# A change to a kernel

A Trainium2 kernel in raw Bass. Each change is traced through the code before it is run; then its result is given, and at the end why.

## The inputs

From the reference program:

~~~python
kernel_name = 'mk_lm_tower_d2_tok_ids256_r4_93718d'
~~~

The reference program's inputs, by name, type and shape:

~~~text
x: int32 [32, 512]
L0_tok_freq_bands: float32 [32]
L0_tok_w1: float32 [64, 128]
L0_tok_b1: float32 [128]
L0_tok_gamma: float32 [128]
L0_tok_beta: float32 [128]
L0_tok_w2: float32 [128, 64]
L0_tok_b2: float32 [64]
L0_attn_w_qkv: float32 [64, 192]
L0_attn_b_qkv: float32 [192]
L0_attn_w_proj: float32 [64, 64]
L0_attn_b_proj: float32 [64]
L0_ffn_router_w: float32 [8, 64]
L0_ffn_w1: float32 [8, 64, 64]
L0_ffn_b1: float32 [8, 64]
L0_ffn_w2: float32 [8, 64, 64]
L0_ffn_b2: float32 [8, 64]
L1_attn_Wqkv: float32 [64, 192]
L1_attn_bqkv: float32 [192]
L1_ffn_Wr: float32 [64, 8]
L1_ffn_br: float32 [8]
L1_ffn_W1: float32 [8, 64, 64]
L1_ffn_b1: float32 [8, 64]
L1_ffn_g1: float32 [8, 64]
L1_ffn_be1: float32 [8, 64]
L1_ffn_m1: float32 [8, 64]
L1_ffn_v1: float32 [8, 64]
L1_ffn_W2: float32 [8, 64, 64]
L1_ffn_b2: float32 [8, 64]
L1_ffn_g2: float32 [8, 64]
L1_ffn_be2: float32 [8, 64]
L1_ffn_m2: float32 [8, 64]
L1_ffn_v2: float32 [8, 64]
L1_ffn_Wo: float32 [8, 64, 64]
L1_ffn_bo: float32 [8, 64]
~~~

## The kernel

This version passes the check below. Parts that the changes do not touch are left out, as marked.

~~~python
from contextlib import ExitStack
import numpy as np
import concourse.bass as bass
from concourse import mybir
F32 = mybir.dt.float32
F32R = mybir.dt.float32r
BF16 = mybir.dt.bfloat16
I32 = mybir.dt.int32
ALU = mybir.AluOpType
ACT = mybir.ActivationFunctionType
AX = mybir.AxisListType.X
NB, T, D = 32, 512, 64
NP = NB // 2
HID = 2 * D
NF = D // 2
NE = 8
EP = NE // 2
NH, DH = 8, 8
HL = NH // 2
ROUTES = 32
KW, DIL = 31, 2
TG = T // DIL
QT = 32
NT = TG // QT
WIN = 64
LN_EPS = 1e-5
BN_EPS = 1e-3
NEG = -1.0e30
# ... lines 29 to 35 stand in the diff
_at = 0
for _name, _n in CONST_PARTS:
    CONST_AT[_name] = (_at, _n)
    _at += _n
CONST_COLS = _at
FIRST_CONST = CONST_AT["center"][0]
def constants():
    c = {}
# ... lines 44 to 50 stand in the diff
    c["dft"] = dft.reshape(4, 128, 2 * NF).transpose(1, 0, 2).reshape(128, -1)
    step = np.float32(2.0 * np.pi / T)
    shift = (step * np.arange(T, dtype=np.float32)[None, :]) * np.arange(NF, dtype=np.float32)[:, None]
    shift = shift.astype(np.float64)
    c["shift"] = np.concatenate([np.cos(shift), np.sin(shift)] * 2, 0)
    k, q = np.arange(128)[:, None], np.arange(128)[None, :]
    c["decay"] = np.where(q >= k, np.power(float(np.float32(ALPHA)), np.maximum(q - k, 0)), 0.0) / np.sqrt(D)
    c["chunk_q"] = np.broadcast_to(np.power(float(np.float32(ALPHA)), q + 1) / np.sqrt(D), (128, 128))
    c["chunk_k"] = np.power(float(np.float32(ALPHA)), 127 - k)
    mask = np.full((4, QT, WIN), NEG)
    for kind, tile in enumerate((0, 1, 2, NT - 1)):
        for r in range(QT):
            first = min(max(tile * QT + r - KW // 2, 0), TG - KW) - window_start(tile)
            mask[kind, r, first:first + KW] = 0.0
    c["winmask"] = np.tile(mask.transpose(1, 0, 2).reshape(QT, -1), (4, 1))
    c["headmask"] = np.kron(np.ones((4, 1)), np.kron(np.eye(HL), np.ones((DH, 1))))
    v = np.zeros((128, 18))
    v[:WIN, 0:8] = v[WIN:2 * WIN, 8:16] = 1.0
    v[:WIN, 16] = v[WIN:2 * WIN, 17] = 1.0
    c["vmask"] = v
    c["rank"] = np.broadcast_to(np.arange(NE, 0, -1), (128, NE))
    pick = np.zeros((4, ROUTES, EP, 128))
    for e in range(NE):
        pick[:, [e, NE + e], e // 2, (e % 2) * 64:(e % 2) * 64 + 64] = 1.0
    c["pick"] = pick.reshape(128, -1)
    parts = np.zeros((4, ROUTES, 2))
    parts[:, 0:2 * NE, 0] = parts[:, 2 * NE:3 * NE, 1] = 1.0
    c["moe_b2"] = parts.reshape(128, 2)
    return np.ascontiguousarray(np.concatenate([c[n] for n, _ in CONST_PARTS], 1).astype(np.float32))
class Buffers:
    pass
def allocate(nc, ctx):
    s = Buffers()
    def sb(name, shape, dt=F32):
        return ctx.enter_context(nc.sbuf_tensor(name, shape, dt))
    s.const = sb("const", [128, CONST_COLS])
    s.h = sb("h", [128, NP, T])
    s.z = sb("z", [128, NB, T])
    s.pick = sb("pick_r", [128, EP, 128], F32R)
    s.winmask = sb("winmask_b", [128, 4, HL, WIN], BF16)
    s.ident_b = sb("ident_b", [128, 128], BF16)
    s.shift = sb("shift_r", [128, T], F32R)
    s.w1s = sb("tok_w1s", [128, HID])
    s.phase = sb("tok_phase", [128, NB])
    s.tok_bias = sb("tok_bias", [128, NB])
    s.tok_w2 = sb("tok_w2", [128, D])
    s.a0_wqk = sb("a0_wqk", [128, 2, 128])
# ... lines 98 to 112 left out
    s.f1_w = s.z[:, NP:NP + EP, :]
    s.f1_r = s.z[:, NP + EP, :]
    s.feat = sb("feat", [128, T])
    s.bn_diag = s.feat[:].rearrange("p (e n) -> p e n", e=EP)
    s.raw = sb("raw", [128, 128 + EP * D + 3 * (NE + EP)])
    at = 0
    def part(*shape):
        nonlocal at
        n = int(np.prod(shape))
# ... lines 122 to 126 left out
    s.loaded = ctx.enter_context(nc.semaphore("loaded"))
    s.bn_ready = ctx.enter_context(nc.semaphore("bn_ready"))
    s.eps = sb("eps", [128, 1])
# ... lines 130 to 141 left out
def const(s, name, rows=128):
    at, n = CONST_AT[name]
    return s.const[0:rows, at:at + n]
# ... lines 145 to 150 left out
def later_loads(s, a):
    experts = lambda t, e: t.rearrange("p (e d) -> p e d", e=e)
    loads = []
    for e2 in range(2):
        n = 64 * e2
        hf = slice(n, n + 64)
# ... lines 157 to 187 left out
def prepare(nc, s, a):
    with ExitStack() as ctx:
        def sb(name, shape, dt=F32):
            return ctx.enter_context(nc.sbuf_tensor(name, shape, dt))
        def sem(name):
            return ctx.enter_context(nc.semaphore(name))
        x_in = sb("x_in", [NB, T], I32)
        signal = sb("signal", [NB, T])
        signal_t = sb("signal_t", [128, 4, NB])
        spec = sb("spec", [NB, 2, NF])
        spec_sq = sb("spec_sq", [NB, 2, NF])
        power = sb("power", [NB, NF])
        is_zero = sb("is_zero", [NB, NF])
        mag = sb("mag", [NB, NF])
        inv = sb("inv", [NB, NF])
        sincos = sb("sincos", [NB, 4, NF])
        mag_t = sb("mag_t", [NF + 1, NB])
        w1m = sb("w1m", [NF + 1, HID])
        rowsum = sb("rowsum", [128, 2])
        ps = [ctx.enter_context(nc.psum_tensor(f"prep_ps{n}", [128, 512], F32)) for n in range(5)]
# ... lines 208 to 210 left out
        block = ctx.enter_context(nc.Block())
        w1 = a["L0_tok_w1"]
        SIGNAL, SIGNAL_T, POWER, SINCOS, MAG_T = 1, 11, 17, 22, 24
        w1_loads = [(w1m[0:NF, :], w1[0:NF, :]), (w1m[NF:NF + 1, :], a["L0_tok_b1"].rearrange("(p n) -> p n", p=1))]
        w1_loads += [(s.w1s[32 * n:32 * n + 32, :], w1[NF:D, :]) for n in range(4)]
        w1_loads += [(s.cols[0:NF, COLS["freq"]:COLS["freq"] + 1], column(a["L0_tok_freq_bands"]))]
# ... lines 217 to 231 left out
        def _(sc):
            sc.dma_start(s.const[:, 0:FIRST_CONST], a["const"][:, 0:FIRST_CONST]).then_inc(const_loaded, 16)
# ... lines 234 to 242 left out
        def _(te):
            te.wait_ge(const_loaded, 16)
            te.wait_ge(dve, SIGNAL)
            for c in range(4):
                nc.tensor.transpose(ps[0][:, c * NB:(c + 1) * NB], signal[:, c * 128:(c + 1) * 128],
                                    const(s, "ident", NB)[:, 0:NB]).then_inc(pe, 1)
            te.wait_ge(dve, SIGNAL_T)
            dft = const(s, "dft").rearrange("p (c n) -> p c n", c=4)
# ... lines 251 to 254 left out
            nc.tensor.transpose(ps[2][:, 0:NB], sincos[:].rearrange("p a b -> p (a b)"),
                                const(s, "ident", NB)[:, 0:NB]).then_inc(pe, 1)
            nc.tensor.transpose(ps[3][0:NF, 0:NB], mag[:], const(s, "ident", NB)[:, 0:NB]).then_inc(pe, 1)
            te.wait_ge(dve, MAG_T)
            nc.tensor.matmul(ps[4][:, 0:NB], w1m[:], mag_t[:], start=True, stop=True).then_inc(pe, 1)
# ... lines 260 to 293 left out
            step(v.tensor_copy(s.shift[:], const(s, "shift")))
# ... lines 295 to 307 left out
            step(v.tensor_tensor(s.shift[up, :], const(s, "shift")[up, :], s.shift[up, :].bitcast(F32), ALU.subtract))
# ... lines 309 to 336 left out
    step(p.tensor_copy(s.ident_b[:], const(s, "ident")))
# ... lines 338 to 347 left out
def done(n):
    return n + (1 + CREDITS)
def give_credits(eng, *semaphores):
    for sem in semaphores:
        eng.sem_inc(sem, CREDITS)
def row(t, n):
    return t[:, bass.ds(n, 1), :].rearrange("p a b -> p (a b)")
class Step:
# ... lines 356 to 359 left out
    def of(self, size):
        return self.turn * (self.unroll // size) + self.offset // size
def staggered(eng, count, unroll, *stages):
    most = max(lead for lead, _ in stages)
    for n in range(-most, 0):
        for lead, stage in stages:
            if n + lead >= 0:
                stage(Step(0, n + lead, unroll))
    last = max(1, -(-most // unroll))
    turns = count // unroll - last
    with eng.Fori(0, turns) as turn:
        for k in range(unroll):
            for lead, stage in stages:
                stage(Step(turn, k + lead, unroll))
    for k in range(last * unroll):
        for lead, stage in stages:
            if k + lead < last * unroll:
                stage(Step(turns, k + lead, unroll))
def unrolled(count, unroll, *stages):
    most = max(lead for lead, _ in stages)
    for n in range(-most, count):
        for lead, stage in stages:
            if 0 <= n + lead < count:
                stage(Step((n + lead) // unroll, (n + lead) % unroll, unroll))
def pool_copy(nc, s, out, in_):
    ones = s.one[:] if len(in_.shape) == 2 else s.one[:].unsqueeze(2)
    return nc.gpsimd.tensor_tensor(out, in_, ones.broadcast_to(in_.shape), ALU.mult)
def spectral_norm(nc, s, a):
    with ExitStack() as ctx:
        def sb(name, shape, dt=F32):
            return [ctx.enter_context(nc.sbuf_tensor(f"sn_{name}{k}", shape, dt)) for k in range(4)]
        def ps(name):
            return [ctx.enter_context(nc.psum_tensor(f"sn_{name}{k}", [128, T], F32)) for k in range(4)]
        def sem(name):
            return ctx.enter_context(nc.semaphore("sn_" + name))
        loads = later_loads(s, a)
        wh, wl = sb("wh", [128, HID], F32R), sb("wl", [128, HID], F32R)
        sq, ln, rstd = sb("sq", [128, T]), sb("ln", [128, T]), sb("rstd", [128, T])
        hid, var = ps("hid"), ps("var")
        s_wh, s_wl, s_hid, s_sq, s_var, s_ln, s_rstd, s_z = [sem(x) for x in ("wh", "wl", "hid", "sq", "var", "ln", "rstd", "z")]
        block = ctx.enter_context(nc.Block())
        @block.gpsimd
        def _(pool):
            give_credits(pool, s_wh)
            def weights(at):
# ... lines 405 to 408 left out
                nc.gpsimd.tensor_tensor(wh[k][:], s.w1s[:], phase.broadcast_to([128, HID]), ALU.mult).then_inc(s_wh, 1)
            staggered(nc.gpsimd, NB, 4, (0, weights))
# ... lines 411 to 418 left out
        def _(te):
            give_credits(te, s_hid, s_var)
            def hidden(at):
                n, k = at.n, at.k
                te.wait_ge(s_wl, done(n))
                te.wait_ge(s_z, done(n - 4))
                nc.tensor.matmul(hid[k][:], wh[k][:], s.shift[:], start=True, stop=False)
                nc.tensor.matmul(hid[k][:], wl[k][:], s.shift[:], start=False, stop=True).then_inc(s_hid, 1)
            def variance(at):
                n, k = at.n, at.k
                te.wait_ge(s_sq, done(n))
                te.wait_ge(s_ln, done(n - 4))
                nc.tensor.matmul(var[k][:], const(s, "mean128"), sq[k][:], start=True, stop=True).then_inc(s_var, 1)
            staggered(nc.tensor, NB, 4, (2, variance), (4, hidden))
        @block.scalar
        def _(sc):
            sc.preload_act_table_set("natural_log_exp_and_others")
            give_credits(sc, s_sq, s_ln, s_rstd)
            def squares(at):
                n, k = at.n, at.k
                sc.wait_ge(s_hid, done(n))
                sc.wait_ge(s_var, done(n - 4))
                nc.scalar.activation(sq[k][:], hid[k][:], ACT.Square, bias=s.tok_bias[:, bass.ds(n, 1)]).then_inc(s_sq, 1)
            def logarithm(at):
                n, k = at.n, at.k
                sc.wait_ge(s_var, done(n))
                sc.wait_ge(s_rstd, done(n - 4))
                nc.scalar.activation(ln[k][:], var[k][:], ACT.Ln, bias=s.eps[:]).then_inc(s_ln, 1)
            def root(at):
                n, k = at.n, at.k
                sc.wait_ge(s_ln, done(n))
                sc.wait_ge(s_z, done(n - 4))
                nc.scalar.activation(rstd[k][:], ln[k][:], ACT.Exp, scale=-0.5).then_inc(s_rstd, 1)
            staggered(nc.scalar, NB, 4, (0, root), (1, logarithm), (3, squares))
            sc.wait_ge(s.bn_ready, 2)
            nc.scalar.activation(s.bn_scale, s.bn_var, ACT.Ln).then_inc(s.bn_ready, 1)
            sc.wait_ge(s.bn_ready, 3)
            nc.scalar.activation(s.bn_scale, s.bn_scale, ACT.Exp, scale=-0.5).then_inc(s.bn_ready, 1)
        @block.vector
        def _(ve):
            give_credits(ve, s_z, s_wl)
            def low(at):
# ... lines 461 to 463 left out
                nc.vector.scalar_tensor_tensor(out=wl[k][:], in0=s.w1s[:], scalar=s.phase[:, bass.ds(n, 1)], in1=wh[k][:].bitcast(F32),
                                               op0=ALU.mult, op1=ALU.subtract).then_inc(s_wl, 1)
            def normalise(at):
                n, k = at.n, at.k
                ve.wait_ge(s_rstd, done(n))
                nc.vector.scalar_tensor_tensor(out=row(s.z, n), in0=hid[k][:], scalar=s.tok_bias[:, bass.ds(n, 1)],
                                               in1=rstd[k][:], op0=ALU.add, op1=ALU.mult).then_inc(s_z, 1)
            staggered(nc.vector, NB, 4, (4, low), (0, normalise))
def tokenizer_output(nc, s):
    with ExitStack() as ctx:
        g = [ctx.enter_context(nc.sbuf_tensor(f"to_g{k}", [128, 2, T], F32)) for k in range(4)]
        y = [ctx.enter_context(nc.psum_tensor(f"to_y{k}", [128, T], F32)) for k in range(4)]
        p_scale, p_bias = [ctx.enter_context(nc.psum_tensor("to_" + x, [128, 512], F32)) for x in ("scale", "bias")]
        s_g, s_y, s_h, s_derived, s_last, s_scaled = [ctx.enter_context(nc.semaphore("to_" + x)) for x in ("g", "y", "h", "derived", "last", "scaled")]
        block = ctx.enter_context(nc.Block())
        @block.scalar
        def _(sc):
            give_credits(sc, s_g)
            def gelu(at):
                sc.wait_ge(s_y, done(at.n - 4))
                nc.scalar.activation(g[at.k][:], s.z[:, bass.ds(at.n * 2, 2), :], ACT.Gelu, scale=col(s, "gamma"),
                                     bias=col(s, "beta")).then_inc(s_g, 1)
            staggered(nc.scalar, NP, 4, (0, gelu))
        @block.gpsimd
        def _(pool):
            n = [0]
            def step(ins):
                ins.then_inc(s_derived, 1)
                n[0] += 1
                pool.wait_ge(s_derived, n[0])
            derive_weights(nc, s, step)
        @block.tensor
        def _(te):
            give_credits(te, s_y)
            def product(at):
                te.wait_ge(s_g, done(at.n))
                te.wait_ge(s_h, done(at.n - 4))
                nc.tensor.matmul(y[at.k][0:64, :], s.tok_w2[:], g[at.k][:, 0, :], start=True, stop=True)
                nc.tensor.matmul(y[at.k][64:128, :], s.tok_w2[:], g[at.k][:, 1, :], start=True, stop=True).then_inc(s_y, 1)
            staggered(nc.tensor, NP, 4, (0, product))
            nc.tensor.matmul(p_bias[:, 0:1], s.a0_wp[:], col(s, "a0_bv"), start=True, stop=True).then_inc(s_last, 1)
            te.wait_ge(s_derived, BN_DIAG)
            nc.tensor.matmul(p_scale[:], const(s, "mean128"), s.feat[:], start=True, stop=True).then_inc(s_last, 1)
        @block.vector
        def _(ve):
            give_credits(ve, s_h)
            def bias(at):
                ve.wait_ge(s_y, done(at.n))
                nc.vector.tensor_scalar(row(s.h, at.n), y[at.k][:], col(s, "tok_b2"), None, ALU.add).then_inc(s_h, 1)
            staggered(nc.vector, NP, 4, (0, bias))
            ve.wait_ge(s_last, 1)
            nc.vector.tensor_tensor(col(s, "a0_bp"), p_bias[:, 0:1], col(s, "a0_bp"), ALU.add)
            ve.wait_ge(s_last, 2)
            w2 = s.f1_w2[:].rearrange("p a b -> p (a b)")
            nc.vector.scalar_tensor_tensor(out=w2, in0=p_scale[:], scalar=float(HID), in1=w2, op0=ALU.mult, op1=ALU.mult)
            nc.vector.memset(s.feat[:], 0.0).then_inc(s_scaled, 1)
            ve.wait_ge(s_scaled, 1)
def window_buffers(nc, ctx):
# ... lines 522 to 569 stand in the diff
                for t in windows:
                    nc.gpsimd.memset(t[:], 0.0).then_inc(s_feat, 1)
                pool.wait_ge(s_feat, 2)
                for t in windows:
                    sums = t[:, :, :, :, 16:18].rearrange("p a b c d -> p (a b c) d")
                    nc.gpsimd.tensor_tensor(sums, sums, const(s, "vmask")[:, 16:18].unsqueeze(1).broadcast_to([128, 2 * NT * NH, 2]), ALU.add)\
                        .then_inc(s_feat, 1)
                pool.wait_ge(s_feat, 4)
            if features:
                give_credits(pool, s_feat)
                def add(at):
                    pool.wait_ge(s_z, done(at.n))
                    pool.wait_ge(s_feat, done(at.n - 1))
                    nc.gpsimd.tensor_tensor(s.feat[:], s.feat[:], row(s.z, at.n), ALU.add).then_inc(s_feat, 1)
                staggered(nc.gpsimd, NP, 4, (0, add))
def neighbourhood_attention(nc, s, v):
    with ExitStack() as ctx:
        def sb(name, shape, dt=F32, n=2):
            return [ctx.enter_context(nc.sbuf_tensor(f"na_{name}{k}", shape, dt)) for k in range(n)]
        def ps(name, shape, n=1):
            return [ctx.enter_context(nc.psum_tensor(f"na_{name}{k}", shape, F32)) for k in range(n)]
        def sem(name):
            return ctx.enter_context(nc.semaphore("na_" + name))
        TURNS = 2 * NP
        GROUPS = 2 * 2 * HL
        kblk = [s.z[:, NP + HL * k:NP + HL * k + HL, :].rearrange("p h (two t) -> p h two t", two=2) for k in range(2)]
        q, kk = sb("q", [128, 2, TG]), sb("k", [128, 2, TG])
        e, et, rowmax = sb("e", [128, GROUPS, WIN]), sb("et", [128, GROUPS // 2, 128]), sb("rowmax", [128, GROUPS])
        rden = sb("rden", [128, GROUPS, 2], n=1)[0]
        on, ot = sb("on", [128, 2, 2, 2, D]), sb("ot", [128, 2, TG])
        p_s = ps("ps", [128, 2, 2, HL * WIN], 2)
        p_t, p_o, p_m = ps("pt", [128, GROUPS // 2, 128])[0], ps("po", [128, 512])[0], ps("pm", [128, 512])[0]
        s_q, s_qd, s_k, s_kd, s_blk, s_v, s_vd, s_score, s_max, s_diff, s_e, s_et, s_etd, s_o, s_rden, s_on, s_ot, s_otd, s_out, s_h = [
            sem(x) for x in ("q", "qd", "k", "kd", "blk", "v", "vd", "score", "max", "diff", "e", "et", "etd", "o", "rden", "on", "ot", "otd", "out", "h")]
        block = ctx.enter_context(nc.Block())
        @block.gpsimd
        def _(pool):
            give_credits(pool, s_blk)
            def keys_by_head(at):
                if at.k == 0:
                    j = at.of(2)
                    pool.wait_ge(s_kd, done(j))
                    pool.wait_ge(s_score, done(2 * j - 3))
                    for h in range(HL):
                        ins = nc.gpsimd.tensor_tensor(kblk[j % 2][:, h, :, :], kk[j % 2][:],
                                                      const(s, "headmask")[:, h:h + 1].unsqueeze(2).broadcast_to([128, 2, TG]), ALU.mult)
                    ins.then_inc(s_blk, 1)
            unrolled(TURNS, 2, (0, keys_by_head))
        @block.tensor
        def _(te):
            give_credits(te, s_q, s_k, s_v, s_score, s_et, s_o, s_ot, s_out)
            def keys(at):
                if at.k == 0:
                    j = at.of(2)
                    te.wait_ge(s_vd, done(2 * j - 2))
                    te.wait_ge(s_otd, done(j - 3))
                    nc.tensor.matmul(p_m[:], s.a0_wqk[:, 1, :], row(s.z, j), start=True, stop=True).then_inc(s_k, 1)
            def queries(at):
                if at.k == 1:
                    j = at.of(2)
                    te.wait_ge(s_kd, done(j))
                    te.wait_ge(s_h, done(j - 3))
                    nc.tensor.matmul(p_m[:], s.a0_wqk[:, 0, :], row(s.z, j), start=True, stop=True).then_inc(s_q, 1)
# ... lines 633 to 638 left out
            def window_values(at):
                j, par = at.of(2), at.k
# ... lines 641 to 644 left out
                else:
                    te.wait_ge(s_qd, done(min(j + 1, NP - 1)))
                    te.wait_ge(s_h, done(j - 2))
                by_head = s.a0_wv[:].rearrange("p (x c d) -> p c x d", c=2, d=DH)
                for t in range(NT):
                    first = par + DIL * window_start(t)
                    window = row(s.z, j)[:, first:first + DIL * (WIN - 1) + 1:DIL]
                    for c in range(2):
                        mm = nc.tensor.matmul(p_m[WIN * c:WIN * c + WIN, 64 * t:64 * t + 64], window, by_head[:, c],
                                              start=True, stop=True, skip_group_check=True)
                mm.then_inc(s_v, 1)
            def turn(at):
                if at.k == 1:
                    j = at.of(2)
# ... lines 659 to 661 left out
                    for par in range(2):
                        for half in range(2):
                            mm = nc.tensor.transpose(p_m[:, par * TG + half * 128:par * TG + half * 128 + 128],
                                                     on[j % 2][:, par, half, :, :].rearrange("p b d -> p (b d)"), const(s, "ident"))
                    mm.then_inc(s_ot, 1)
            def project(at):
                if at.k == 1:
                    j = at.of(2)
                    te.wait_ge(s_otd, done(j))
                    te.wait_ge(s_kd, done(min(j + 3, NP - 1)))
                    te.wait_ge(s_vd, done(min(2 * j + 4, TURNS - 1)))
                    nc.tensor.matmul(p_m[:], s.a0_wp[:], ot[j % 2][:].rearrange("p a b -> p (a b)"), start=True, stop=True).then_inc(s_out, 1)
            def scores(at):
                j, par = at.of(2), at.k
# ... lines 676 to 680 left out
                for _, c, b, f in tiles[:16]:
                    r = slice(32 * (2 * b + f), 32 * (2 * b + f) + 32)
                    kind = (0, 1, 1, 2)[c]
                    nc.tensor.matmul(p_s[b][QT * c:QT * c + QT, f, :, :], s.ident_b[r, r], s.winmask[r, kind:kind + 2, :, :],
                                     start=True, stop=False, skip_group_check=True)
                for half, c, b, f in tiles:
                    r = slice(32 * (2 * b + f), 32 * (2 * b + f) + 32)
                    t = 4 * half + c
                    w = window_start(t)
                    mm = nc.tensor.matmul(p_s[b][QT * c:QT * c + QT, f, half, :], q[j % 2][r, par, t * QT:t * QT + QT],
                                          kblk[j % 2][r, :, par, w:w + WIN], start=False, stop=True, skip_group_check=True)
                mm.then_inc(s_score, 1)
            def transposes(b):
                def stage(at):
                    te.wait_ge(s_e, done(2 * at.n + b))
                    te.wait_ge(s_etd, done(2 * at.n + b - 1))
                    for c in range(GROUPS // 2):
                        mm = nc.tensor.transpose(p_t[:, c, :], e[b][:, 2 * c:2 * c + 2, :].rearrange("p h w -> p (h w)"), const(s, "ident"))
                    mm.then_inc(s_et, 1)
                return stage
            def values(b):
                def stage(at):
                    j, par = at.of(2), at.k
# ... lines 704 to 707 left out
                    for f in range(2):
                        for half in range(2):
                            for c2 in range(2):
                                hp = 2 * f + c2
                                at_col = ((half * 2 + b) * HL + hp) * 18
                                for t in range(4):
                                    mm = nc.tensor.matmul(p_o[QT * t:QT * t + QT, at_col:at_col + 18],
                                                          et[b][:, (f * 2 + half) * 2 + c2, QT * t:QT * t + QT],
                                                          v[j % 2][:, par * NT + 4 * half + t, b, hp, :], start=True, stop=True, skip_group_check=True)
                    mm.then_inc(s_o, 1)
                return stage
            unrolled(TURNS, 2, (3, scores), (3, even_values), (5, queries),
# ... lines 720 to 722 left out
        def _(sc):
            sc.preload_act_table_set("natural_log_exp_and_others")
            give_credits(sc, s_qd, s_kd, s_vd, s_e, s_etd, s_otd)
            def fetch_queries(at):
                if at.k == 1:
                    j = at.of(2)
                    sc.wait_ge(s_q, done(j))
                    sc.wait_ge(s_score, done(2 * j - 3))
                    nc.scalar.activation(q[j % 2][:], p_m[:].rearrange("p (t two) -> p two t", two=2), ACT.Identity, bias=col(s, "a0_bq")).then_inc(s_qd, 1)
            def fetch_keys(at):
                if at.k == 0:
                    j = at.of(2)
                    sc.wait_ge(s_k, done(j))
                    sc.wait_ge(s_blk, done(j - 2))
                    nc.scalar.activation(kk[j % 2][:], p_m[:].rearrange("p (t two) -> p two t", two=2), ACT.Identity, bias=col(s, "a0_bk")).then_inc(s_kd, 1)
# ... lines 738 to 752 left out
            def exponential(b):
                def stage(at):
                    sc.wait_ge(s_diff, done(2 * at.n + b))
                    nc.scalar.activation(e[b][:], e[b][:], ACT.Exp, scale=float(DH) ** -0.5).then_inc(s_e, 1)
# ... lines 757 to 772 left out
        def _(ve):
# ... lines 774 to 783 left out
            def normalise(at):
# ... lines 785 to 790 left out
                nc.vector.tensor_tensor(on[j % 2][:, par].rearrange("p a b (h c d) -> p (a b h) c d", c=2, d=DH),
                                        o[:, :, 0:16].rearrange("p g (c d) -> p g c d", c=2),
                                        rden[:].unsqueeze(3).broadcast_to([128, GROUPS, 2, DH]), ALU.mult).then_inc(s_on, 1)
# ... lines 794 to 801 left out
def mixture_of_experts(nc, s):
    with ExitStack() as ctx:
        def sb(name, shape, dt=F32, n=2):
            return [ctx.enter_context(nc.sbuf_tensor(f"me_{name}{k}", shape, dt)) for k in range(n)]
        def ps(name, shape, n=1):
            return [ctx.enter_context(nc.psum_tensor(f"me_{name}{k}", shape, F32)) for k in range(n)]
        PAIRS = 4
# ... lines 809 to 818 left out
        s_rl, s_lt, s_rt, s_route, s_gap, s_tanh, s_ctin = [ctx.enter_context(nc.semaphore("me_" + x)) for x in (
            "rl", "lt", "rt", "route", "gap", "tanh", "s_ctin")]
        LINKS = 20
        s_zero, s_hz, s_t, s_ct, s_w1, s_c, s_g, s_gw, s_w2, s_h = [
            ctx.enter_context(nc.semaphore("me_" + x)) for x in ("zero", "hz", "t", "ct", "w1", "c", "g", "gw", "w2", "h")]
        block = ctx.enter_context(nc.Block())
# ... lines 825 to 828 left out
        def _(pool):
            nc.gpsimd.memset(ct_in[:], 0.0).then_inc(s_zero, 1)
            give_credits(pool, s_hz)
            def tokens(at):
                nc.gpsimd.tensor_tensor(row(s.h, at.n), row(s.h, at.n), row(s.z, at.n), ALU.add).then_inc(s_hz, 1)
            unrolled(NP, 2, (0, tokens))
        @block.tensor
        def _(te):
            give_credits(te, s_t, s_w1, s_c, s_w2, s_rl, s_rt)
            def logits_of(at):
                c = at.of(16)
                if at.k == 0:
                    te.wait_ge(s_route, LINKS * c + (LINKS * (CREDITS - 1) + 1))
                    for j in range(PAIRS):
                        mm = nc.tensor.matmul(p_r[32 * j:32 * j + 32, :], s.moe_wr[:, 0:32], row(s.z, PAIRS * c + j), start=True, stop=True, skip_group_check=True)
                    mm.then_inc(s_rl, 1)
                if at.k == 1:
                    te.wait_ge(s_lt, done(c))
                    for tile in range(4):
                        mm = nc.tensor.transpose(p_r[:, tile * 128:tile * 128 + 128], logits_t[:, tile * 128:tile * 128 + 128], const(s, "ident"))
                    mm.then_inc(s_rt, 1)
            def turn(at):
                if at.k % 8 == 0:
                    two, part = at.of(8), at.k // 8
                    te.wait_ge(s_ctin, done(at.of(16)))
                    te.wait_ge(s_ct, done(two - 1))
                    for c in range(4):
                        mm = nc.tensor.transpose(p_t[:, c * 128:c * 128 + 128], ct_in[:, c, 2 * part:2 * part + 2, :, :].rearrange("p j b n -> p (j b n)"),
                                                 const(s, "ident"))
                    mm.then_inc(s_t, 1)
            def first(at):
                slot, ep = where(at)
                te.wait_ge(s_g, done(at.n - 1))
                for b in range(2):
                    for e2 in range(2):
                        mm = nc.tensor.matmul(p_1[half[e2], b, :], s.moe_w1[half[b], 2 * ep + e2, :], row(s.z, at.of(4))[half[b], :],
                                              start=True, stop=True, skip_group_check=True)
                mm.then_inc(s_w1, 1)
            def spread(at):
                slot, ep = where(at)
                routes = ct[at.of(8) % 2]
                if at.k % 8 == 0:
                    te.wait_ge(s_ct, done(at.of(8)))
                te.wait_ge(s_gw, done(at.n - 1))
                for b in range(2):
                    rows = slice((2 * slot + b) * ROUTES, (2 * slot + b + 1) * ROUTES)
                    mm = nc.tensor.matmul(p_c[:, b, :], s.pick[rows, ep, :], routes[rows, :], start=True, stop=True, skip_group_check=True)
                mm.then_inc(s_c, 1)
                if ep == 0:
                    te.wait_ge(s_h, done(at.of(4) - 2))
                    nc.tensor.matmul(p_y[slot][:], s.moe_b2[half[slot], :], routes[half[slot], :], start=True, stop=False, skip_group_check=True)
            def second(at):
                slot, ep = where(at)
                te.wait_ge(s_gw, done(at.n))
                for b in range(2):
                    mm = nc.tensor.matmul(p_y[slot][half[b], :], s.moe_w2[:, ep, :], gw[at.k % 2][:, b, :], start=False, stop=(ep == EP - 1),
                                          skip_group_check=True)
                mm.then_inc(s_w2, 1)
            unrolled(EP * NP, 16, (2, first), (1, spread), (0, second), (4, turn), (18, logits_of))
        @block.scalar
        def _(sc):
            give_credits(sc, s_ct, s_g, s_lt, s_tanh)
            def router(at):
# ... lines 892 to 896 left out
                if at.k == 5:
                    sc.wait_ge(s_gap, done(c))
                    nc.scalar.activation(gap[:], gap[:], ACT.Tanh, scale=0.5).then_inc(s_tanh, 1)
            def gelu(at):
# ... lines 901 to 903 left out
                nc.scalar.activation(g[at.k % 2][:], p_1[:], ACT.Gelu, bias=col(s, "moe_b1", ep)).then_inc(s_g, 1)
            def fetch(at):
                if at.k % 8 == 0:
                    sc.wait_ge(s_t, done(at.of(8)))
                    sc.wait_ge(s_c, done(at.n - 9))
                    nc.scalar.activation(ct[at.of(8) % 2][:], p_t[:], ACT.Copy).then_inc(s_ct, 1)
            unrolled(EP * NP, 16, (2, gelu), (4, fetch), (18, router))
        @block.vector
        def _(ve):
# ... lines 913 to 916 left out
            def wide(x):
# ... lines 918 to 980 left out
            def weigh(at):
# ... lines 982 to 984 left out
                nc.vector.tensor_tensor(gw[at.k % 2][:], p_c[:], g[at.k % 2][:], ALU.mult).then_inc(s_gw, 1)
            def residual(at):
                slot, ep = where(at)
                if ep == EP - 1:
# ... lines 989 to 991 left out
                    nc.vector.tensor_tensor(row(s.h, i), p_y[slot][:], row(s.h, i), ALU.add).then_inc(s_h, 1)
            unrolled(EP * NP, 16, (1, weigh), (0, residual), (18, router))
CHUNK = 128
CHUNKS = T // CHUNK
def decayed_attention(nc, s):
    with ExitStack() as ctx:
        def sb(name, shape, n=2):
            return [ctx.enter_context(nc.sbuf_tensor(f"da_{name}{k}", shape, F32)) for k in range(n)]
        def ps(name, shape):
            return ctx.enter_context(nc.psum_tensor("da_" + name, shape, F32))
# ... lines 1002 to 1007 left out
        s_zero, s_qk, s_qkd, s_v, s_vd, s_qd, s_s, s_sm, s_w, s_st, s_state, s_y, s_h, *s_zin = [
            ctx.enter_context(nc.semaphore("da_" + x)) for x in ("zero", "qk", "qkd", "v", "vd", "s_qd", "s", "s_sm", "w", "st", "state", "y", "h", "zin0", "zin1")]
        block = ctx.enter_context(nc.Block())
# ... lines 1011 to 1022 left out
        def _(pool):
            nc.gpsimd.memset(state[:], 0.0).then_inc(s_zero, 1)
            give_credits(pool, s_qd)
            def decayed_queries(at):
                pool.wait_ge(s_qkd, done(at.n))
                pool.wait_ge(s_y, done(at.n - 2))
                nc.gpsimd.tensor_tensor(qd[at.k][:].rearrange("p (c n) -> p c n", c=CHUNKS - 1),
                                        q[at.k][:, CHUNK:].rearrange("p (c n) -> p c n", c=CHUNKS - 1),
                                        const(s, "chunk_q").unsqueeze(1).broadcast_to([128, CHUNKS - 1, CHUNK]), ALU.mult).then_inc(s_qd, 1)
            unrolled(NP, 2, (0, decayed_queries))
        @block.tensor
        def _(te):
            give_credits(te, s_qk, s_v, s_s, s_w, s_y)
            def project(at):
                k = at.k
                te.wait_ge(s_zin[k], at.of(2) * 32 + 32)
                te.wait_ge(s_qkd, done(at.n - 1))
                for x in range(2):
                    for b in range(2):
                        z = row(s.z, at.n) if b == x else swapped[k][:]
                        mm = nc.tensor.matmul(p_qk[half[b], x, :], s.a1_wqk[half[x], :], z[half[x], :], start=True, stop=True, skip_group_check=True)
                mm.then_inc(s_qk, 1)
                te.wait_ge(s_vd, done(at.n - 1))
                for c in range(CHUNKS):
                    for b in range(2):
                        mm = nc.tensor.matmul(p_v[:, b, chunk(c)], row(s.z, at.n)[half[b], chunk(c)], s.a1_wvk[half[b], :, :].rearrange("p a b -> p (a b)"),
                                              start=True, stop=True, skip_group_check=True)
                mm.then_inc(s_v, 1)
            def scores(at):
# ... lines 1052 to 1054 left out
                for c in range(CHUNKS):
                    for b in range(2):
                        mm = nc.tensor.matmul(p_s[:, b, chunk(c)], kk[k][half[b], chunk(c)], q[k][half[b], chunk(c)], start=True, stop=True, skip_group_check=True)
                mm.then_inc(s_s, 1)
                te.wait_ge(s_vd, done(at.n))
                te.wait_ge(s_st, done(at.n - 1))
                for j in range(CHUNKS - 1):
                    for b in range(2):
                        mm = nc.tensor.matmul(p_w[half[b], D * j:D * j + D], kd[k][:, b, j, :], v[k][:, b, j, :], start=True, stop=True, skip_group_check=True)
                mm.then_inc(s_w, 1)
            def outputs(at):
# ... lines 1066 to 1073 left out
                for c in range(1, CHUNKS):
                    mm = nc.tensor.matmul(p_y[:, chunk(c)], state[:, c - 1, :], qd[k][:, chunk(c - 1)], start=False, stop=(c == CHUNKS - 1), skip_group_check=True)
                mm.then_inc(s_y, 1)
            unrolled(NP, 2, (0, scores), (1, project), (0, outputs))
        @block.scalar
        def _(sc):
            give_credits(sc, s_qkd)
            def fetch(at):
# ... lines 1082 to 1086 left out
                nc.scalar.activation(kk[k][:], p_qk[:, 1, :], ACT.Identity, bias=col(s, "a1_bk")).then_inc(s_qkd, 1)
            unrolled(NP, 2, (0, fetch))
        @block.vector
        def _(ve):
            give_credits(ve, s_vd, s_sm, s_st, s_h)
            ve.sem_inc(s_state, 2 * CREDITS)
            def values(at):
# ... lines 1094 to 1097 left out
                bias = [s.a1_bvk[:, m, :].unsqueeze(1).broadcast_to([128, 2 * CHUNKS, D]) for m in range(2)]
                nc.vector.tensor_tensor(v[k][:].rearrange("p b c d -> p (b c) d"), fetched[:, 0], bias[0], ALU.add)
                nc.vector.scalar_tensor_tensor(out=kd[k][:].rearrange("p b c d -> p (b c) d"), in0=fetched[:, 1], scalar=const(s, "chunk_k"), in1=bias[1],
                                               op0=ALU.mult, op1=ALU.add).then_inc(s_vd, 1)
            def decay(at):
# ... lines 1103 to 1105 left out
                nc.vector.tensor_tensor(sm[k][:].rearrange("p b c n -> p (b c) n"), p_s[:].rearrange("p b (c n) -> p (b c) n", c=CHUNKS),
                                        const(s, "decay").unsqueeze(1).broadcast_to([128, 2 * CHUNKS, CHUNK]), ALU.mult).then_inc(s_sm, 1)
# ... lines 1108 to 1119 left out
            def residual(at):
                ve.wait_ge(s_y, done(at.n))
                nc.vector.tensor_tensor(row(s.h, at.n), p_y[:], row(s.h, at.n), ALU.add).then_inc(s_h, 1)
            ve.wait_ge(s_zero, 1)
            unrolled(NP, 2, (0, decay), (0, states), (1, values), (0, residual))
def soft_router(nc, s):
    with ExitStack() as ctx:
        def sb(name, shape):
            return ctx.enter_context(nc.sbuf_tensor("sr_" + name, shape, F32))
        logits, w = sb("logits", [128, 4, NE]), sb("w", [128, 4, NE])
        top, total = sb("top", [128, 4]), sb("total", [128, 4])
        wide_w = sb("wide", [128, 4, NE, D])
        ps = [ctx.enter_context(nc.psum_tensor(f"sr_p{k}", [128, 4, 128], F32)) for k in range(6)]
        s_p, s_v, s_a = [ctx.enter_context(nc.semaphore("sr_" + x)) for x in ("pe", "dve", "act")]
        block = ctx.enter_context(nc.Block())
        @block.tensor
        def _(te):
            for c in range(4):
                nc.tensor.matmul(ps[0][:, c, :], s.feat[:, c * 128:c * 128 + 128], s.f1_wr[:], start=True, stop=True).then_inc(s_p, 1)
# ... lines 1139 to 1141 left out
                    nc.tensor.matmul(ps[1 + ep][:, c, :], wide_w[:, c, 2 * ep:2 * ep + 2, :].rearrange("p a b -> p (a b)"), const(s, "ident"),
                                     start=True, stop=True).then_inc(s_p, 1)
# ... lines 1144 to 1148 left out
        def _(sc):
            sc.preload_act_table_set("natural_log_exp_and_others")
            sc.wait_ge(s_v, 4)
            nc.scalar.activation(w[:], logits[:], ACT.Exp).then_inc(s_a, 1)
            for ep in range(EP):
                sc.wait_ge(s_p, 4 + 4 * (ep + 1))
                nc.scalar.activation(s.f1_w[:, ep, :], ps[1 + ep][:].rearrange("p a b -> p (a b)"), ACT.Copy).then_inc(s_a, 1)
            sc.wait_ge(s_p, 24)
            nc.scalar.activation(s.f1_r, ps[5][:].rearrange("p a b -> p (a b)"), ACT.Copy).then_inc(s_a, 1)
        @block.vector
        def _(ve):
# ... lines 1160 to 1164 left out
            def wide(t):
# ... lines 1166 to 1177 left out
def soft_experts(nc, s, out):
    with ExitStack() as ctx:
        def sb(name, shape, n=2):
            return [ctx.enter_context(nc.sbuf_tensor(f"se_{name}{k}", shape, F32)) for k in range(n)]
        def ps(name, shape, n=1):
            return [ctx.enter_context(nc.psum_tensor(f"se_{name}{k}", shape, F32)) for k in range(n)]
# ... lines 1184 to 1187 left out
        s_hr, s_w1, s_a1, s_w2, s_a2, s_wo, s_res, s_t, s_rows, *s_zin = [
            ctx.enter_context(nc.semaphore("se_" + x)) for x in ("hr", "w1", "s_a1", "w2", "s_a2", "wo", "s_res", "t", "s_rows", "zin0", "zin1")]
        s_out = [ctx.enter_context(nc.semaphore(f"se_out{k}")) for k in range(2)]
        block = ctx.enter_context(nc.Block())
# ... lines 1192 to 1195 left out
        def _(pool):
            give_credits(pool, s_hr)
            def shift(at):
                nc.gpsimd.tensor_tensor(row(s.h, at.n), row(s.h, at.n), s.f1_r, ALU.add).then_inc(s_hr, 1)
            unrolled(NP, 2, (0, shift))
        @block.tensor
        def _(te):
            give_credits(te, s_w1, s_w2, s_wo, s_t)
            def first(at):
                slot, ep = where(at)
                if ep == 0:
                    te.wait_ge(s_zin[slot], at.of(8) * 32 + 32)
                te.wait_ge(s_a1, done(at.n - 2))
                for e2 in range(2):
                    for b in range(2):
                        z = row(s.z, at.of(4)) if b == e2 else swapped[slot]
                        mm = nc.tensor.matmul(p_1[at.k % 2][half[b], e2, :], s.f1_w1[half[e2], 2 * ep + e2, :], z[half[e2], :],
                                              start=True, stop=True, skip_group_check=True)
                mm.then_inc(s_w1, 1)
            def second(at):
# ... lines 1216 to 1218 left out
                for b in range(2):
                    for e2 in range(2):
                        mm = nc.tensor.matmul(p_2[half[e2], b, :], s.f1_w2[half[b], 2 * ep + e2, :], a1[at.k % 2][half[b], e2, :],
                                              start=True, stop=True, skip_group_check=True)
                mm.then_inc(s_w2, 1)
            def third(at):
                _, ep = where(at)
                te.wait_ge(s_a2, done(at.n))
                if ep == 0:
                    te.wait_ge(s_res, done(at.of(4) - 1))
                for b in range(2):
                    mm = nc.tensor.matmul(p_y[half[b], :], s.f1_wo[:, ep, :], a2[at.k % 2][:, b, :], start=(ep == 0), stop=(ep == EP - 1),
                                          skip_group_check=True)
                mm.then_inc(s_wo, 1)
            def turn(at):
                slot, ep = where(at)
                if ep == EP - 1:
# ... lines 1236 to 1238 left out
                    for c in range(4):
                        mm = nc.tensor.transpose(p_t[:, c * 128:c * 128 + 128], res[slot][:, c::4], const(s, "ident"))
                    mm.then_inc(s_t, 1)
            unrolled(EP * NP, 8, (3, first), (2, second), (1, third), (0, turn))
        @block.scalar
        def _(sc):
            give_credits(sc, s_a1, s_rows)
            def relu(at):
# ... lines 1247 to 1249 left out
                for e2 in range(2):
                    ins = nc.scalar.activation(a1[at.k % 2][:, e2, :], p_1[at.k % 2][:, e2, :], ACT.Relu,
                                               scale=col(s, "f1_g1", 2 * ep + e2), bias=col(s, "f1_be1", 2 * ep + e2))
                ins.then_inc(s_a1, 1)
            def fetch(at):
                slot, ep = where(at)
                if ep == EP - 1:
                    sc.wait_ge(s_t, done(at.of(4)))
                    sc.wait_ge(s_out[slot], at.of(8) * 16 + 16)
# ... lines 1259 to 1262 left out
        def _(ve):
            give_credits(ve, s_a2, s_res)
            def weigh(at):
# ... lines 1266 to 1268 left out
                nc.vector.scalar_tensor_tensor(out=a2[at.k % 2][:], in0=p_2[:], scalar=col(s, "f1_be2", ep),
                                               in1=s.f1_w[:, ep, :].unsqueeze(1).broadcast_to([128, 2, T]),
                                               op0=ALU.max, op1=ALU.mult).then_inc(s_a2, 1)
            def residual(at):
                slot, ep = where(at)
                if ep == EP - 1:
# ... lines 1275 to 1278 left out
                    nc.vector.tensor_tensor(res[slot][:], p_y[:], row(s.h, i), ALU.add).then_inc(s_res, 1)
            unrolled(EP * NP, 8, (1, weigh), (0, residual))
        @block.sync
        def _(sp):
# ... lines 1283 to 1294 left out
            for x in s_out:
                sp.wait_ge(x, 16 * (1 + NP // 2))
# ... lines 1297 to 1331 left out
~~~

## The check

Each version is built for the chip and then run in the instruction-level simulator with its race detector on. The run must end, and the outputs must be finite and agree with the reference within bounds. A version can fail by a data race, a semaphore race, a deadlock, NaN or inf, wrong values, a read of memory that it has not written, or a refusal by the build. The simulator fills memory that was never written with NaN and refuses most reads of bytes that still belong to an earlier tile.

## Change 1, to the kernel above

~~~diff
--- before.py
+++ after.py
@@ -29,7 +29,7 @@
 ALPHA = 0.99
 def window_start(t):
     return min(max(t * QT - KW // 2, 0), TG - WIN)
-CONST_PARTS = [("ident", 128), ("dft", 4 * 2 * NF), ("shift", T), ("center", 128), ("mean64", 128), ("mean128", 128),
+CONST_PARTS = [("ident", 128), ("dft", 4 * 2 * NF), ("shift", T), ("center", 128), ("mean64", 32), ("select", 128), ("mean128", 128),
                ("decay", 128), ("chunk_q", 128), ("chunk_k", 1), ("winmask", 4 * WIN), ("headmask", HL), ("vmask", 18), ("rank", NE),
                ("pick", EP * 128), ("moe_b2", 2)]
 CONST_AT = {}
@@ -44,7 +44,8 @@
     c["ident"] = np.eye(128)
     block = np.kron(np.eye(2), np.full((D, D), 1.0 / D))
     c["center"] = np.eye(128) - block
-    c["mean64"] = block
+    c["mean64"] = np.kron(np.eye(2, 32), np.full((D, 1), 1.0 / D))
+    c["select"] = np.tile(np.kron(np.eye(32, 2), np.ones((1, D))), (4, 1))
     c["mean128"] = np.full((128, 128), 1.0 / HID)
     t = np.arange(T)[:, None] * np.arange(NF)[None, :] % T * (2 * np.pi / T)
     dft = np.concatenate([np.cos(t), -np.sin(t)], 1)
@@ -522,48 +523,67 @@
     return [ctx.enter_context(nc.sbuf_tensor(f"na_v{k}", [128, 2 * NT, 2, HL, 18], F32)) for k in range(2)]
 def layer_norm(nc, s, tag, features=False, windows=None):
     with ExitStack() as ctx:
-        def sb(name):
-            return [ctx.enter_context(nc.sbuf_tensor(f"{tag}_{name}{k}", [128, T], F32)) for k in range(4)]
-        sq, ln, rstd = sb("sq"), sb("ln"), sb("rstd")
-        cen, var = [[ctx.enter_context(nc.psum_tensor(f"{tag}_{x}{k}", [128, T], F32)) for k in range(4)] for x in ("cen", "var")]
-        s_cen, s_sq, s_var, s_ln, s_rstd, s_z, s_feat = [ctx.enter_context(nc.semaphore(f"{tag}_s_{x}"))
-                                                         for x in ("cen", "sq", "var", "ln", "rstd", "z", "feat")]
+        def sb(name, n):
+            return [ctx.enter_context(nc.sbuf_tensor(f"{tag}_{name}{k}", [128, T], F32)) for k in range(n)]
+        def ps(name, n):
+            return [ctx.enter_context(nc.psum_tensor(f"{tag}_{name}{k}", [128, T], F32)) for k in range(n)]
+        sq, rstd = sb("sq", 8), sb("rstd", 2)
+        cen, var, wide = ps("cen", 3), ps("var", 1)[0], ps("wide", 4)
+        s_cen, s_sq, s_moved, s_var, s_ln, s_rstd, s_wide, s_z, s_feat = [ctx.enter_context(nc.semaphore(f"{tag}_s_{x}"))
+                                                                         for x in ("cen", "sq", "moved", "var", "ln", "rstd", "wide", "z", "feat")]
         block = ctx.enter_context(nc.Block())
         @block.tensor
         def _(te):
-            give_credits(te, s_cen, s_var)
+            give_credits(te, s_cen, s_var, s_wide)
             def centre(at):
-                te.wait_ge(s_z, done(at.n - 4))
-                nc.tensor.matmul(cen[at.k][:], const(s, "center"), row(s.h, at.n), start=True, stop=True).then_inc(s_cen, 1)
+                te.wait_ge(s_moved, done(at.n - 3))
+                nc.tensor.matmul(cen[at.n % 3][:], const(s, "center"), row(s.h, at.n), start=True, stop=True).then_inc(s_cen, 1)
             def variance(at):
-                te.wait_ge(s_sq, done(at.n))
-                te.wait_ge(s_ln, done(at.n - 4))
-                nc.tensor.matmul(var[at.k][:], const(s, "mean64"), sq[at.k][:], start=True, stop=True).then_inc(s_var, 1)
-            staggered(nc.tensor, NP, 4, (2, variance), (4, centre))
+                if at.k == 3:
+                    te.wait_ge(s_sq, done(at.n))
+                    te.wait_ge(s_ln, done(at.of(4) - 1))
+                    for j in range(4):
+                        mm = nc.tensor.matmul(var[32 * j:32 * j + 32, :], const(s, "mean64"), sq[(at.n - 3 + j) % 8][:], start=True, stop=True,
+                                              skip_group_check=True)
+                    mm.then_inc(s_var, 1)
+            def spread(at):
+                if at.k == 3:
+                    q = at.of(4)
+                    te.wait_ge(s_rstd, done(q))
+                    te.wait_ge(s_z, done(4 * q - 1))
+                    for j in range(4):
+                        r = slice(32 * j, 32 * j + 32)
+                        mm = nc.tensor.matmul(wide[j][:], const(s, "select")[r, :], rstd[q % 2][r, :], start=True, stop=True, skip_group_check=True)
+                    mm.then_inc(s_wide, 1)
+            unrolled(NP, 4, (9, centre), (4, variance), (3, spread))
         @block.scalar
         def _(sc):
             sc.preload_act_table_set("natural_log_exp_and_others")
             give_credits(sc, s_sq, s_ln, s_rstd)
             def squares(at):
-                sc.wait_ge(s_cen, done(at.n))
-                sc.wait_ge(s_var, done(at.n - 4))
-                nc.scalar.activation(sq[at.k][:], cen[at.k][:], ACT.Square).then_inc(s_sq, 1)
-            def logarithm(at):
-                sc.wait_ge(s_var, done(at.n))
-                sc.wait_ge(s_rstd, done(at.n - 4))
-                nc.scalar.activation(ln[at.k][:], var[at.k][:], ACT.Ln, bias=s.eps[:]).then_inc(s_ln, 1)
-            def root(at):
-                sc.wait_ge(s_ln, done(at.n))
-                sc.wait_ge(s_z, done(at.n - 4))
-                nc.scalar.activation(rstd[at.k][:], ln[at.k][:], ACT.Exp, scale=-0.5).then_inc(s_rstd, 1)
-            staggered(nc.scalar, NP, 4, (0, root), (1, logarithm), (3, squares))
+                sc.wait_ge(s_moved, done(at.n))
+                sc.wait_ge(s_var, done((at.n - 8) // 4))
+                nc.scalar.activation(sq[at.n % 8][:], row(s.z, at.n), ACT.Square).then_inc(s_sq, 1)
+            def deviations(at):
+                if at.k == 3:
+                    q = at.of(4)
+                    sc.wait_ge(s_var, done(q))
+                    sc.wait_ge(s_wide, done(q - 2))
+                    nc.scalar.activation(rstd[q % 2][:], var[:], ACT.Ln, bias=s.eps[:]).then_inc(s_ln, 1)
+                    sc.wait_ge(s_ln, done(q))
+                    nc.scalar.activation(rstd[q % 2][:], rstd[q % 2][:], ACT.Exp, scale=-0.5).then_inc(s_rstd, 1)
+            unrolled(NP, 4, (7, squares), (4, deviations))
         @block.vector
         def _(ve):
-            give_credits(ve, s_z)
+            give_credits(ve, s_moved, s_z)
+            def move(at):
+                ve.wait_ge(s_cen, done(at.n))
+                nc.vector.tensor_copy(row(s.z, at.n), cen[at.n % 3][:]).then_inc(s_moved, 1)
             def normalise(at):
-                ve.wait_ge(s_rstd, done(at.n))
-                nc.vector.tensor_tensor(row(s.z, at.n), cen[at.k][:], rstd[at.k][:], ALU.mult).then_inc(s_z, 1)
-            staggered(nc.vector, NP, 4, (0, normalise))
+                ve.wait_ge(s_wide, done(at.of(4)))
+                ve.wait_ge(s_sq, done(at.n))
+                nc.vector.tensor_tensor(row(s.z, at.n), wide[at.k][:], row(s.z, at.n), ALU.mult).then_inc(s_z, 1)
+            unrolled(NP, 4, (8, move), (0, normalise))
         @block.gpsimd
         def _(pool):
             if windows:
~~~

### Trace

1. The hunks in order.
 - `CONST_PARTS`: `mean64` shrinks from 128 to 32 columns and `select` (128) is added after it.
 - `constants()`: new values for `mean64`, plus `select`.
 - `layer_norm` buffers: `sq` x8 and `rstd` x2 in SBUF; PSUM `cen` x3, `var` x1, `wide` x4; new semaphores `moved` and `wide`; `ln` is gone.
 - Tensor: `centre` uses slot n%3; `variance` runs per four pairs into 32-partition strips; `spread` is new.
 - Scalar: squares now read `s.z`; Ln and Exp run once per four pairs, in place in `rstd`.
 - Vector: `move` is new, and `normalise` works in place on `s.z`. All three engines use `unrolled`.

2. Do the constant shapes match? `np.kron(np.eye(2, 32), [64,1])` is [128, 32], with 1/64 in column 0 for rows 0-63 and in column 1 for rows 64-127. `np.kron(np.eye(32, 2), [1,64])` is [32, 128], tiled to [128, 128]. Both widths match the list. `FIRST_CONST` is the offset of `center`, 128+256+512 = 896, unchanged. No printed line outside `layer_norm` reads `mean64`; omitted lines cannot be judged. `const` grows by 32 columns, 128 bytes per partition, while `layer_norm` drops from 12 to 10 buffers of 2 KiB.

3. Is the algebra right? `var[32j:32j+32]` = mean64.T @ sq gives the two variances in rows 32j and 32j+1, and zeros in the other 30. Ln(0 + eps) is finite, and Exp gives about 316 for eps 1e-5. `wide[j]` = select[r].T @ rstd[r]: output rows 0-63 take strip row 0, rows 64-127 take row 1, and the 30 filler rows multiply zeros. All finite, so no NaN arises. The result is centred value times rstd, as before.

4. PSUM and operand rules. 3+1+4 = 8 tensors of 2 KiB fill exactly 8 banks. The four variance matmuls have K=128, M=32 and output starts 0/32/64/96, so they are column tiles in separate quadrants of one bank. By the Trainium skill's PSUM page a `start` clears bits only for the bank and written quadrants, so no strip disturbs another. The spread matmuls are different row tiles, which that page forbids in one bank at once; here `wide[j][:]` gives each its own bank. Both operands start at partition 32j, so the row tile agrees. `normalise` has one PSUM input (`wide`) and one SBUF input, which is legal.

5. Engine orders by hand. `unrolled` iterates n from -most to 15.
 - Tensor: c0..c8, v(q0), c9, spread(q0), c10, c11, c12, v(q1), c13, spread(q1), c14, c15, v(q2), spread(q2), v(q3), spread(q3).
 - Scalar: sq0..sq6, dev0, sq7..sq10, dev1, sq11..sq14, dev2, sq15, dev3.
 - Vector: m0..m8, z0, m9, z1, m10, z2, m11, z3, m12, z4, m13, z5, m14, z6, m15, z7, z8..z15.

6. Does the first group deadlock? c8 waits moved(5), which needs only cen5. v(q0) waits sq3, before dev0 on Scalar, and ln(-1), met by credits. dev0 waits var(0), which Tensor issues after c8. c9 waits moved(6). spread(q0) waits rstd(0) and z(-1). m8 needs cen8, and z0 needs wide(0); nothing before spread(q0) on Tensor needs z0 or m9. It runs.

7. Middle group. c11 waits moved(8), before z0. c12 waits moved(9), after z0, whose wide(0) is already issued. v(q1) waits sq7 and ln(0); sq7 follows dev0. dev1 follows sq10, which needs m10 and so cen10, available. spread(q1) waits rstd(1) and z(3); z3 follows m11, which needs cen11, issued earlier. z4 needs wide(1), after c13, which waits moved(10), before z2. No cycle.

8. Last groups. c15 waits moved(12), issued before z4. v(q2) waits sq11. sq14 needs m14, after z5, whose wide(1) is issued. dev2 waits var(2) and wide(0). spread(q2) waits z(7), after m15 with cen15 present. v(q3) waits sq15 and ln(2); dev3 waits var(3) and wide(1); spread(q3) waits z(11), covered by wide(2). Everything ends.

9. Are reused slots protected?
 - `cen[n%3]`: c3 waits moved(0), by `done(at.n - 3)`.
 - `sq[n%8]`: sq8 waits var(0), which read slots 0-3; sq11 also var(0); sq12 waits var((12-8)//4 = 1), for slots 4-7. For n < 8 the index is -2 or -1, met by the credits.
 - `var`: v(q) waits ln(q-1), the only reader.
 - `rstd[q%2]`: Ln waits wide(q-2).
 - `wide[j]`: spread(q) waits z(4q-1), the last reader of the previous group.

10. Same-engine dependencies. The Vector page warns that a same-engine read after write needs a wait. `move(n)` writes row n and `normalise(n)` reads and rewrites it. Is there an order? `normalise` waits `s_sq` done(n), and `squares` incremented it only after `sc.wait_ge(s_moved, done(at.n))`. So the move had completed, and Scalar's read of the row is finished too. Ln then Exp in place is guarded by `sc.wait_ge(s_ln, done(q))`. Ln(q) over Exp(q-2) is ordered through rstd(q-2) to spread to wide(q-2).

11. One increment for four matmuls: `mm.then_inc` sits on the last. The TensorE page states that matmuls complete in issue order, row tiles included, so the count covers all four. Column tiles behave alike.

12. Semaphore ownership. `s_moved` and `s_z` are credited and raised by Vector, `s_cen`, `s_var` and `s_wide` by Tensor, `s_sq`, `s_ln` and `s_rstd` by Scalar. `s_ln`, `s_rstd`, `s_var` and `s_wide` rise once per q, and every wait uses q: `done(at.of(4))`, `done((at.n - 8) // 4)`, `done(q - 2)`. `s_z` and `s_sq` stay per n, matching `done(4 * q - 1)` and `done(at.n)`.

13. Does the pool's `add` see centred but unscaled rows? It waits `s_z`, raised only by `normalise`, sixteen times. Nothing writes row n afterwards in this block, so `s.feat` sums final rows. The window branch uses `s_feat` only and is untouched.

14. Weighing. The riskiest new access is the in-place `normalise` of a row that Vector itself moved and Scalar squares; `ve.wait_ge(s_sq, done(at.n))` closes it through `s_moved`. Residual risk lies in omitted readers of `mean64` and the unseen space total. The forecast is that the version should pass.

Verdict before the run: it passes the check (chance of passing: 92 in 100).

### Result

The version passed the check. It also gave the right result on a Trainium2 chip.

## Why change 1 passed

A near version failed with a data race:

~~~text
PsumBankConflict: PSUM bank conflict (core 0): Activation READ(ln0_cen0) and the earlier DVE READ(ln0_cen0) both use PSUM bank 0, partitions 0-31, and nothing orders them: the earlier instruction is DVE instruction #110 and engine Activation is only synchronized with DVE instructions through #109.
Prior Instruction I-1178 : DVE TensorCopy wait:S[ln0_s_cen]>=17 out=[dt.float32@z_set:[[16384, 128], [1, 512]]] in=[dt.float32@ln0_cen0_set:[[512, 128], [1, 512]]]  update:S[ln0_s_moved]++1
[cut]
~~~

From that version to this one:

~~~diff
--- before.py
+++ after.py
@@ -537,5 +537,4 @@
             give_credits(te, s_cen, s_var, s_wide)
             def centre(at):
-                te.wait_ge(s_sq, done(at.n - 3))
                 te.wait_ge(s_moved, done(at.n - 3))
                 nc.tensor.matmul(cen[at.n % 3][:], const(s, "center"), row(s.h, at.n), start=True, stop=True).then_inc(s_cen, 1)
@@ -557,5 +556,5 @@
                         mm = nc.tensor.matmul(wide[j][:], const(s, "select")[r, :], rstd[q % 2][r, :], start=True, stop=True, skip_group_check=True)
                     mm.then_inc(s_wide, 1)
-            unrolled(NP, 4, (7, centre), (4, variance), (0, spread))
+            unrolled(NP, 4, (9, centre), (4, variance), (3, spread))
         @block.scalar
         def _(sc):
@@ -563,7 +562,7 @@
             give_credits(sc, s_sq, s_ln, s_rstd)
             def squares(at):
-                sc.wait_ge(s_cen, done(at.n))
+                sc.wait_ge(s_moved, done(at.n))
                 sc.wait_ge(s_var, done((at.n - 8) // 4))
-                nc.scalar.activation(sq[at.n % 8][:], cen[at.n % 3][:], ACT.Square).then_inc(s_sq, 1)
+                nc.scalar.activation(sq[at.n % 8][:], row(s.z, at.n), ACT.Square).then_inc(s_sq, 1)
             def deviations(at):
                 if at.k == 3:
@@ -574,5 +573,5 @@
                     sc.wait_ge(s_ln, done(q))
                     nc.scalar.activation(rstd[q % 2][:], rstd[q % 2][:], ACT.Exp, scale=-0.5).then_inc(s_rstd, 1)
-            unrolled(NP, 4, (5, squares), (2, deviations))
+            unrolled(NP, 4, (7, squares), (4, deviations))
         @block.vector
         def _(ve):
@@ -583,7 +582,7 @@
             def normalise(at):
                 ve.wait_ge(s_wide, done(at.of(4)))
-                ve.wait_ge(s_moved, done(at.n))
+                ve.wait_ge(s_sq, done(at.n))
                 nc.vector.tensor_tensor(row(s.z, at.n), wide[at.k][:], row(s.z, at.n), ALU.mult).then_inc(s_z, 1)
-            unrolled(NP, 4, (6, move), (0, normalise))
+            unrolled(NP, 4, (8, move), (0, normalise))
         @block.gpsimd
         def _(pool):
~~~

The most fragile place is the one PSUM bank behind each `cen` slot. PSUM may not be accessed by two engines in the same bank and quadrant at once, reads against reads included. The Trainium skill's PSUM page states this and the message enforces it.

In this version only `move` reads `cen[at.n % 3]`. `squares` has `sc.wait_ge(s_moved, done(at.n))` and reads `row(s.z, at.n)` in SBUF, so ScalarE never touches the `cen` banks. `te.wait_ge(s_moved, done(at.n - 3))` holds TensorE until that sole reader is done. The in-place multiply is kept behind the square by `ve.wait_ge(s_sq, done(at.n))`.

The near version let both engines read `cen[at.n % 3]` after the same `s_cen` count. Its message names exactly that pair: Activation READ and DVE READ of `ln0_cen0`, bank 0, with DVE instruction #110 a `TensorCopy` that waits only on `ln0_s_cen` and Activation synchronized only through #109. Its `te.wait_ge(s_sq, done(at.n - 3))` together with `te.wait_ge(s_moved, done(at.n - 3))` ordered the next write after both readers, but not one reader against the other. This version passed on a chip too; no chip result is shown for the near version.

The trace in hindsight. The forecast was right. Steps 9 and 10 decided it: `centre` waits for `move`, and `squares` follows `s_moved`, with `normalise` behind `s_sq`. The trace never says outright that ScalarE and VectorE would otherwise share a `cen` bank, the hazard of the near version; step 1 only notes that squares now read `s.z`, and step 9 names no reader of `cen`. The issue orders in step 5, recounted from leads 9/4/3, 7/4 and 8/0, hold. The result settles the doubts left by omitted lines: other readers of `mean64` and the space total.

To carry over. When a second engine is given work on a PSUM result, check whether both engines read the same bank and quadrant after the same semaphore count; there a read against a read needs an order too, or the second reader should take an SBUF copy behind the first reader's semaphore.
